# A change to a kernel

A Trainium2 kernel in raw Bass. Each change is traced through the code before it is run; then its result is given, and at the end why.

## The inputs

The reference program's inputs, by name, type and shape:

~~~text
dense_ctx: float32 [2048, 16]
ids: int32 [2048, 24]
tbl_0: float32 [125000, 16]
tbl_1: float32 [125000, 16]
tbl_2: float32 [125000, 16]
tbl_3: float32 [1250, 16]
tbl_4: float32 [12500, 16]
tbl_5: float32 [1250, 16]
tbl_6: float32 [12500, 16]
tbl_7: float32 [125000, 16]
tbl_8: float32 [125000, 16]
tbl_9: float32 [1000, 16]
tbl_10: float32 [125000, 16]
tbl_11: float32 [1250, 16]
tbl_12: float32 [12500, 16]
tbl_13: float32 [125000, 16]
tbl_14: float32 [125000, 16]
tbl_15: float32 [125000, 16]
tbl_16: float32 [125000, 16]
tbl_17: float32 [12500, 16]
tbl_18: float32 [12500, 16]
tbl_19: float32 [1000, 16]
tbl_20: float32 [125000, 16]
tbl_21: float32 [12500, 16]
tbl_22: float32 [125000, 16]
tbl_23: float32 [1000, 16]
W_top1: float32 [208, 512]
b_top1: float32 [512]
W_top2: float32 [512, 256]
b_top2: float32 [256]
W_top3: float32 [256, 1]
L0_rec_W0: float32 [576, 64]
L0_rec_W1: float32 [1536, 64]
L0_rec_W2: float32 [1536, 64]
~~~

## The kernel

This version passes the check below.

~~~python
from contextlib import ExitStack
import concourse.bass as bass
from concourse import mybir
F32 = mybir.dt.float32
BF16 = mybir.dt.bfloat16
I32 = mybir.dt.int32
U32 = mybir.dt.uint32
ALU = mybir.AluOpType
ACT = mybir.ActivationFunctionType
AX = mybir.AxisListType
B, F, D, H, DENSE = 2048, 24, 16, 64, 16
T1, T2 = 512, 256
TB = 128
TILES = B // TB
PAIRS = 2 * TILES
PB = TB // 2
COLS = PB * D
BLK = COLS // 2
BB = BLK // D
CH = COLS // 128
CB = 128 // D
PARTS = 3
KX = PARTS * F
SH = 15
SHC = 5
ONE = SHC * F
FC = F // 2
GF = FC + 1
WIDE = 7
WIDE_LOADS = [(5, 9), (9, 12)]
GP = 4
def spread_schedule():
    one = [("one", c) for c in range(3)]
    two = [("two", c) for c in range(FC)]
    by_dma, through_psum = one[2:] + two[FC - WIDE:], one[:2] + two[:FC - WIDE]
    full = [step for both in zip(by_dma, through_psum + [None]) for step in both if step]
    return full, [step for step in full if step[0] == "one"], [step for step in full if step[0] == "two"]
FULL, FIRST, LAST = spread_schedule()
PER_SLOT = len(FULL)
SPREADS = PER_SLOT - WIDE - 1
SUM_AT = 7
LAG = 1
NZ = 5
PICKS = [FC * 128, 2 * ONE, F, 128]
class Slot:
    def __init__(self, q, r, number=None):
        self.q, self.r = q, r
        n = number
        self.one = n is None or n < PAIRS
        self.two = n is None or 1 <= n <= PAIRS
        self.gram = n is None or 2 <= n
        self.steps = FULL if self.one and self.two else FIRST if self.one else LAST if self.two else []
        self.split = n != 0 and (r % 2 == 0 or n == 1) and (n is None or n <= PAIRS - 4)
        self.turn = r % 2 == 1 and (n is None or n <= PAIRS - 3)
        self.group_ends = self.gram and (r - 2) % GP == GP - 1
        self.number = n
        self.done = 0 if n == 0 else q * PER_SLOT - (PER_SLOT - 3)
        self.spreads_done = 0 if n == 0 else q * SPREADS - (SPREADS - 2)
        self.spread_at = [p for p, step in enumerate(self.steps) if step[1] < (2 if step[0] == "one" else FC - WIDE)]
    def nth(self, pos):
        return self.done + (pos + 1)
    def of(self, kind):
        return [p for p, step in enumerate(self.steps) if step[0] == kind]
    def nth_spread(self, pos):
        return self.spreads_done + (self.spread_at.index(pos) + 1)
    def place(self, pos):
        return (self.spread_at.index(pos) + (self.number != 0 and self.r % 2 == 0)) % 2
    def buffer(self, pos):
        return (pos + (3 if self.number != 0 else 0)) % NZ
assert PER_SLOT % NZ == 0 and SPREADS % 2 == 1
def tower(nc, x):
    with ExitStack() as ctx:
        def sb(name, shape, dt=F32):
            return ctx.enter_context(nc.sbuf_tensor(name, shape, dt))
        def sem(name):
            return ctx.enter_context(nc.semaphore(name))
        w0a = sb("w0a", [ONE, 3, H])
        w0b = sb("w0b", [ONE, 2, H])
        unlike = sb("unlike", [ONE, 1])
        w1 = sb("w1", [128, FC, H])
        w2 = sb("w2", [128, FC, H])
        wt1a = sb("wt1a", [2 * H, T1])
        wt1b = sb("wt1b", [H + DENSE, T1])
        wt2 = sb("wt2", [128, T1 // 128, T2])
        wt3 = sb("wt3", [128, T2 // 128])
        bt1 = sb("bt1", [128, T1 // 128])
        bt2 = sb("bt2", [128, T2 // 128])
        picks = sb("picks", [128, sum(PICKS)], BF16)
        at = [sum(PICKS[:n]) for n in range(len(PICKS) + 1)]
        spread_two = picks[0:KX, at[0]:at[1]].rearrange("k (c m) -> k c m", c=FC)
        spread_one = picks[0:KX, at[1]:at[2]].rearrange("k (c m) -> k c m", c=2)
        collect = picks[0:KX, at[2]:at[3]]
        ident = picks[:, at[3]:at[4]]
        ident_f32 = sb("ident_f32", [128, 128])
        own_row = sb("own_row", [128, CB])
        idx = sb("idx", [128, 2, F], I32)
        emb = sb("emb", [TB, 2, F, D])
        rest = sb("rest", [TB, F, D])
        parts = sb("parts", [TB, D, PARTS, F], BF16)
        x0s = sb("x0s", [KX, 2, TB * D], BF16)
        rep = sb("rep", [ONE, 2, COLS])
        prod = sb("prod", [128, NZ, 2, BLK])
        x1 = sb("x1", [128, 2, COLS])
        x2 = sb("x2", [128, BLK])
        x2t = sb("x2t", [128, CH // 2, 2, H])
        x0t = sb("x0t", [128, 2, CH, F])
        diag = sb("diag", [128, 2, CH, CB, 1 + F])
        sum1 = sb("sum1", [128, PAIRS * BB])
        gram = sb("gram", [128, GF, GP * PB])
        ahead = sb("ahead", [ONE, 2, COLS])
        wide = sb("wide", [128, 2, WIDE, COLS])
        z12 = sb("z12", [2 * H, B])
        z0d = sb("z0d", [H + DENSE, B])
        h1 = [x1[:].rearrange("p a c -> p (a c)"),
              diag[:].rearrange("p a c b f -> p (a c b f)")[:, 0:4 * 512]]
        h2 = [sb(f"h2{n}", [128, 2 * 512])[:, :] for n in range(2)] + [prod[:, n].rearrange("p b c -> p (b c)") for n in range(2)]
        y = sb("y", [128, 512])
        ps = [ctx.enter_context(nc.psum_tensor(f"spread{i}", [128, 2, BLK], F32)) for i in range(2)]
        acc1 = ctx.enter_context(nc.psum_tensor("acc1", [128, BLK], F32))
        acc2 = ctx.enter_context(nc.psum_tensor("acc2", [128, BLK], F32))
        misc = [ctx.enter_context(nc.psum_tensor(f"misc{i}", [128, BLK], F32)) for i in range(2)]
        weights_in = sem("weights_in")
        ids_in = [sem(f"ids_in{i}") for i in range(2)]
        gathered = [sem(f"gathered{i}") for i in range(2)]
        stored = sem("stored")
        w0_summed = sem("w0_summed")
        diag_ones, picks_done = sem("diag_ones"), sem("picks_done")
        hi_done, rest_done, mid_done, lo_done = sem("hi_done"), sem("rest_done"), sem("mid_done"), sem("lo_done")
        turned, turn_copied = sem("turned"), sem("turn_copied")
        rep_in = [sem(f"rep_in{i}") for i in range(2)]
        spread = sem("spread")
        multiplied = sem("multiplied")
        contracted = sem("contracted")
        acc1_summed, x1_copied, x2_copied = sem("acc1_summed"), sem("x1_copied"), sem("x2_copied")
        x0t_ready, x0t_copied = sem("x0t_ready"), sem("x0t_copied")
        diag_done = sem("diag_done")
        x2t_ready, x2t_copied = sem("x2t_ready"), sem("x2t_copied")
        gram_ready, gram_copied = sem("gram_ready"), sem("gram_copied")
        out2_ready, z12_copied, z0_copied = sem("out2_ready"), sem("z12_copied"), sem("z0_copied")
        x0_stored = sem("x0_stored")
        wide_in = [sem(f"wide_in{i}") for i in range(2)]
        mm1_ready, h1_done = sem("mm1_ready"), sem("h1_done")
        mm2_ready, h2_done = sem("mm2_ready"), sem("h2_done")
        mm3_ready, y_done = sem("mm3_ready"), sem("y_done")
        picks_f32 = prod[:].rearrange("p a b c -> p (a b c)")[:, 0:sum(PICKS)]
        loads = [
            (picks_f32, x["picks"]), (ident_f32[:, :], x["picks"][:, -128:]), (own_row[:, :], x["own_row"]),
        ]
        loads += [(w0a[:, :, :], x["w0_upper"].rearrange("(c p) o -> p c o", p=ONE)),
                  (w0b[:, :, :], x["w0_lower"].rearrange("(c p) o -> p c o", p=ONE)), (unlike[:, :], x["unlike"])]
        loads += [(w1[:, :, :], x["w1"].rearrange("(c p) o -> p c o", p=128))]
        loads += [(w2[:, :, :], x["w2"].rearrange("(c p) o -> p c o", p=128))]
        loads += [(wt1a[:, :], x["wt1"][H:3 * H, :]), (wt1b[0:H, :], x["wt1"][0:H, :]),
                  (wt1b[H:H + DENSE, :], x["wt1"][3 * H:3 * H + DENSE, :]),
                  (z0d[H:H + DENSE, :], x["dense_t"]), (wt2[:, :, :], x["wt2"].rearrange("(c p) n -> p c n", p=128)),
                  (wt3[:, :], x["wt3"]), (bt1[:, :], x["bt1"]), (bt2[:, :], x["bt2"])]
        ALL_LOADED = 16 * len(loads)
        def gathers_of(tile):
            return 16 * F * (tile // 2 + 1)
        def wide_loads(p):
            return 16 * 2 * len(WIDE_LOADS) * (p // 2 + 1)
        def rep_loads(p):
            return 16 * 2 * (p // 2 + 1)
        def load_wide(eng, half, p, parity):
            rows = x["x0_rows"][0:F].rearrange("(c h) n -> h c n", h=2)
            for first, end in WIDE_LOADS:
                src = rows[half:half + 1, first:end, bass.ds(p * COLS, COLS)].broadcast_to([H, end - first, COLS])
                eng.dma_start(wide[H * half:H * half + H, parity, first - (FC - WIDE):end - (FC - WIDE), :], src)\
                   .then_inc(wide_in[parity], 16)
        block = ctx.enter_context(nc.Block())
        @block.sync
        def _(sp):
            def fetch_ids(s, tile, before):
                sp.wait_ge(gathered[s], before)
                sp.dma_start(idx[:, s, :], x["ids"][bass.ds(tile * TB, TB), :]).then_inc(ids_in[s], 16)
            def store_x0(s, tile, gathered_value):
                sp.wait_ge(gathered[s], gathered_value)
                for first, fields in ((0, F), (F, SH - 1)):
                    rows = x["x0_rows"][first:first + fields].rearrange("f (b d) -> b f d", d=D)
                    sp.dma_start(rows[bass.ds(tile * TB, TB)], emb[:, s, 0:fields]).then_inc(x0_stored, 16)
                sp.wait_ge(x0_stored, tile * 32 + 32)
            def load_rep(p, parity):
                cols = bass.ds(p * COLS, COLS)
                src = x["x0_rows"][0:F, cols].unsqueeze(1).broadcast_to([F, SHC, COLS])
                sp.dma_start(rep[:, parity, :], src).then_inc(rep_in[parity], 16)
                src = x["x0_windows"][2 * SHC:2 * SHC + F, :, cols]
                sp.dma_start(ahead[:, parity, :], src).then_inc(rep_in[parity], 16)
            for t in range(2):
                sp.dma_start(idx[:, t, :], x["ids"][t * TB:(t + 1) * TB, :]).then_inc(ids_in[t], 16)
            for dst, src in loads:
                sp.dma_start(dst, src).then_inc(weights_in, 16)
            store_x0(0, 0, gathers_of(0))
            load_rep(0, 0)
            fetch_ids(0, 2, gathers_of(0))
            load_rep(1, 1)
            load_wide(sp, 0, 0, 0)
            load_wide(sp, 0, 1, 1)
            store_x0(1, 1, gathers_of(1))
            sp.wait_ge(multiplied, 3)
            load_rep(2, 0)
            fetch_ids(1, 3, gathers_of(1))
            def slot_loads(p, r, tile, gathered_value, ids, last):
                sp.wait_ge(multiplied, p * PER_SLOT - (PER_SLOT - 3))
                load_wide(sp, 0, p, r % 2)
                if tile is not None:
                    s = (r // 2 + 1) % 2
                    store_x0(s, tile, gathered_value)
                if not last:
                    load_rep(p + 1, (r + 1) % 2)
                if ids:
                    fetch_ids(s, tile + 2, gathered_value)
            with sp.Fori(0, (PAIRS - 8) // 4) as i:
                for j in range(4):
                    odd = j % 2 == 1
                    slot_loads(i * 4 + (2 + j), (2 + j) % 4, i * 2 + (3 + j) // 2 if odd else None,
                               i * (16 * F) + 16 * F * ((3 + j) // 4 + 1), odd, False)
            for p in range(PAIRS - 6, PAIRS):
                tile = (p + 1) // 2 if p % 2 and p < PAIRS - 1 else None
                slot_loads(p, p % 4, tile, gathers_of(tile) if tile else None, False, p == PAIRS - 1)
            sp.wait_ge(y_done, 1)
            sp.dma_start(x["out"].rearrange("(n b) a -> n (b a)", n=4), y[0:128:32, :]).then_inc(stored, 16)
            sp.wait_ge(stored, 16)
        @block.gpsimd
        def _(pool):
            def gather(s, first, last):
                for f in range(first, last):
                    nc.gpsimd.indirect_dma_start(
                        out=emb[:, s, f, :], out_offset=None, in_=x["tables"][f],
                        in_offset=bass.IndirectOffsetOnAxis(ap=idx[:, s, f:f + 1].bitcast(U32), axis=0),
                    ).then_inc(gathered[s], 16)
            def diagonals(slot):
                q, s = slot.q, (slot.r - 1) % 2
                pool.wait_ge(x0t_copied, q)
                if slot.gram:
                    pool.wait_ge(gram_ready, q * 2 - 3)
                nc.gpsimd.tensor_tensor(
                    diag[:, s, :, :, 1:1 + F], x0t[:, s, :, :].unsqueeze(2).broadcast_to([128, CH, CB, F]),
                    own_row[:, :].unsqueeze(1).unsqueeze(3).broadcast_to([128, CH, CB, F]), ALU.mult,
                ).then_inc(diag_done, 1)
            for s in range(2):
                pool.wait_ge(ids_in[s], 16)
                gather(s, 0, F)
            pool.wait_ge(weights_in, ALL_LOADED)
            for s in range(2):
                nc.gpsimd.tensor_copy(diag[:, s, :, :, 0],
                                      own_row[:, :].unsqueeze(1).broadcast_to([128, CH, CB])).then_inc(diag_ones, 1)
            def slot_work(slot, fetch):
                s, half = slot.r // 2, slot.r % 2
                if fetch and half == 0:
                    if slot.number is None:
                        ids_value, rest_value = fetch
                    else:
                        t = slot.q // 2
                        ids_value, rest_value = 16 * ((t + 2) // 2 + 1), t + 1
                    pool.wait_ge(ids_in[s], ids_value)
                    pool.wait_ge(rest_done, rest_value)
                    pool.wait_ge(x0_stored, rest_value * 32)
                if slot.two:
                    diagonals(slot)
                if fetch:
                    gather(s, *((14, F) if half else (0, 14)))
            slot_work(Slot(0, 0, 0), True)
            slot_work(Slot(1, 1, 1), True)
            with pool.Fori(0, (PAIRS - 8) // 4) as i:
                for j in range(4):
                    t0 = 1 + j // 2
                    slot_work(Slot(i * 4 + (2 + j), (2 + j) % 4),
                              (i * 16 + 16 * ((t0 + 2) // 2 + 1), i * 2 + (t0 + 1)))
            for n in range(PAIRS - 6, PAIRS + 1):
                slot_work(Slot(n, n % 4, n), n < PAIRS - 4)
        @block.scalar
        def _(act):
            copy = ACT.Copy
            def split_hi(s, gathered_value, turned_value):
                act.wait_ge(gathered[s], gathered_value)
                if turned_value is not None:
                    act.wait_ge(turned, turned_value)
                nc.scalar.activation(parts[:, :, 0, :].rearrange("p d f -> p f d"), emb[:, s, :, :], copy)\
                    .then_inc(hi_done, 1)
            def split_mid(rest_value):
                act.wait_ge(rest_done, rest_value)
                nc.scalar.activation(parts[:, :, 1, :].rearrange("p d f -> p f d"), rest[:, :, :], copy)\
                    .then_inc(mid_done, 1)
            def copy_turned(s, g, value):
                act.wait_ge(turned, value)
                nc.scalar.activation(
                    x0s[:, s, :].rearrange("k (b d) -> k d b", d=D)[:, g * 8:g * 8 + 8, :],
                    misc[g][0:KX, :].bitcast(BF16).rearrange("k (d b) -> k d b", b=TB), copy,
                ).then_inc(turn_copied, 1)
            def copy_x1(slot):
                act.wait_ge(acc1_summed, slot.q + 1)
                for blk in range(2):
                    for half in range(2):
                        c = nc.scalar.activation(x1[H * half:H * half + H, slot.r % 2, blk * BLK:(blk + 1) * BLK],
                                                 acc1[H * blk:H * blk + H, :], copy)
                c.then_inc(x1_copied, 1)
            def copy_x2(slot):
                act.wait_ge(contracted, slot.nth(slot.of("two")[-1]))
                nc.scalar.activation(x2[:, :], acc2[:, :], copy).then_inc(x2_copied, 1)
            def copy_gram(slot, part):
                q = slot.q
                act.wait_ge(gram_ready, q * 2 + (part - 3))
                cols = CH // 2 * CB
                first = (slot.r - 2) % GP * PB + part * cols
                nc.scalar.activation(
                    gram[:, :, first:first + cols].rearrange("p f (c b) -> p c b f", b=CB),
                    misc[part][:, 0:cols * GF].rearrange("p (c b f) -> p c b f", b=CB, f=GF), copy,
                ).then_inc(gram_copied, 1)
            def copy_sum1():
                z0 = z0d[0:H, :].rearrange("p (q k b) -> p k q b", k=2, b=BB)
                for k in range(2):
                    last = nc.scalar.activation(z0[:, k], sum1[H * k:H * k + H, :].rearrange("p (q b) -> p q b", b=BB), copy)
                last.then_inc(z0_copied, 1)
            def hidden1(nb):
                for m in range(T1 // 128):
                    n = nb * (T1 // 128) + m
                    act.wait_ge(mm1_ready, n + 1)
                    if m == 0 and nb >= 2:
                        act.wait_ge(mm2_ready, 2 * (nb - 1))
                    nc.scalar.activation(h1[nb % 2][:, m * 512:(m + 1) * 512], ps[n % 2][:, 0, :], ACT.Relu,
                                         bias=bt1[:, m:m + 1]).then_inc(h1_done, 1)
            def copy_out2(g):
                act.wait_ge(out2_ready, g + 1)
                for k in range(2):
                    half = GP * PB // 2
                    nc.scalar.activation(z12[H:2 * H, bass.ds(g * (GP * PB) + k * half, half)],
                                         misc[0][H * k:H * k + H, 0:half], copy)
                nc.scalar.activation(z12[0:H, bass.ds(g * (GP * PB), GP * PB)], gram[0:H, 0, :], copy)\
                    .then_inc(z12_copied, 1)
            def slot_work(slot, gathered_value, group):
                q, r = slot.q, slot.r
                tile_s = (1 if slot.number == 1 else r // 2 + 1) % 2
                if slot.two:
                    act.wait_ge(x0t_ready, q)
                    if slot.number != 1:
                        act.wait_ge(diag_done, q - 1)
                    nc.scalar.activation(x0t[:, (r - 1) % 2, :, :], misc[0][:, 0:CH * F].rearrange("p (c f) -> p c f", f=F),
                                         copy).then_inc(x0t_copied, 1)
                if slot.gram:
                    act.wait_ge(x2t_ready, q - 1)
                    nc.scalar.activation(x2t[:, :, :, :].rearrange("p c k o -> p (c k o)"), misc[1][:, :], copy)\
                        .then_inc(x2t_copied, 1)
                    if not slot.two:
                        hidden1(0)
                if slot.split:
                    T = 1 if slot.number == 1 else None
                    split_hi(tile_s, gathered_value, 2 if T else q + 2)
                if slot.gram:
                    copy_gram(slot, 0)
                    copy_gram(slot, 1)
                if slot.one and slot.number != 1:
                    if slot.number == 0:
                        act.wait_ge(rep_in[0], rep_loads(0))
                        load_wide(act, 1, 0, 0)
                        load_wide(act, 1, 1, 1)
                    else:
                        act.wait_ge(multiplied, q * PER_SLOT - (PER_SLOT - 3))
                        act.wait_ge(x0_stored, slot.tile * 32 + 32)
                        load_wide(act, 1, q, r % 2)
                if slot.split:
                    split_mid(2 if slot.number == 1 else T_of(slot))
                if slot.turn:
                    copy_turned(((r + 1) // 2) % 2, 0, q + 2)
                    copy_turned(((r + 1) // 2) % 2, 1, q + 3)
                if slot.one:
                    copy_x1(slot)
                if slot.gram and not slot.two:
                    hidden1(1)
                if slot.group_ends:
                    copy_out2(group)
                if slot.two:
                    copy_x2(slot)
            def T_of(slot):
                return slot.half + 2 if slot.half is not None else slot.q // 2 + 2
            act.wait_ge(weights_in, ALL_LOADED)
            nc.scalar.activation(picks[:, :], picks_f32, copy).then_inc(picks_done, 1)
            split_hi(0, gathers_of(0), None)
            split_mid(1)
            copy_turned(0, 0, 1)
            copy_turned(0, 1, 2)
            for n in (0, 1):
                slot = Slot(n, n, n)
                slot.half = None
                slot_work(slot, gathers_of(1), None)
            with act.Fori(0, (PAIRS - 4) // 4) as i:
                for j in range(4):
                    slot = Slot(i * 4 + (2 + j), (2 + j) % 4)
                    slot.half = slot.tile = i * 2 + (1 + j // 2)
                    slot_work(slot, i * (16 * F) + 16 * F * ((2 + j // 2) // 2 + 1), i)
            for n in range(PAIRS - 2, PAIRS + 2):
                slot = Slot(n, n % 4, n)
                slot.half, slot.tile = None, n // 2
                slot_work(slot, None, PAIRS // GP - 1)
                if n == PAIRS:
                    copy_sum1()
            hidden1(2)
            hidden1(3)
        @block.vector
        def _(dve):
            def split_rest(s, hi_value):
                dve.wait_ge(hi_done, hi_value)
                nc.vector.tensor_tensor(rest[:, :, :], emb[:, s, :, :], parts[:, :, 0, :].rearrange("p d f -> p f d"),
                                        ALU.subtract).then_inc(rest_done, 1)
            def split_lo(mid_value):
                dve.wait_ge(mid_done, mid_value)
                nc.vector.tensor_tensor(parts[:, :, 2, :].rearrange("p d f -> p f d"), rest[:, :, :],
                                        parts[:, :, 1, :].rearrange("p d f -> p f d"), ALU.subtract)\
                    .then_inc(lo_done, 1)
            def product(slot, pos, step):
                nth = slot.nth(pos)
                if slot.number is None or nth - NZ > 0:
                    dve.wait_ge(contracted, nth - NZ)
                through_psum = pos in slot.spread_at
                if through_psum:
                    dve.wait_ge(spread, slot.nth_spread(pos))
                    operand = ps[slot.place(pos)][:, :, :].rearrange("p a c -> p (a c)")
                dst = prod[:, slot.buffer(pos)]
                if step[0] == "one":
                    if pos == slot.of("one")[0]:
                        dve.wait_ge(rep_in[slot.r % 2], slot.rep_value)
                    if not through_psum:
                        operand = ahead[:, slot.r % 2, :]
                    nc.vector.tensor_tensor(dst[0:ONE].rearrange("p a c -> p (a c)"), operand[0:ONE],
                                            rep[:, slot.r % 2, :], ALU.mult).then_inc(multiplied, 1)
                else:
                    if pos == slot.of("two")[0]:
                        dve.wait_ge(x1_copied, slot.q)
                    if not through_psum:
                        if pos == min(set(slot.of("two")) - set(slot.spread_at)):
                            dve.wait_ge(wide_in[(slot.r - 1) % 2], slot.wide_value)
                        operand = wide[:, (slot.r - 1) % 2, step[1] - (FC - WIDE), :]
                    nc.vector.tensor_tensor(dst.rearrange("p a c -> p (a c)"), operand, x1[:, (slot.r - 1) % 2, :], ALU.mult).then_inc(multiplied, 1)
            def sum_x1(slot):
                dve.wait_ge(contracted, slot.nth(slot.of("one")[-1]))
                nc.vector.tensor_reduce(sum1[:, bass.ds(slot.q * BB, BB)], acc1[:, :].rearrange("p (b d) -> p b d", d=D),
                                        AX.X, ALU.add).then_inc(acc1_summed, 1)
            def slot_work(slot):
                T = None
                for pos, step in enumerate(slot.steps):
                    product(slot, pos, step)
                    if slot.split and pos == (2 if slot.number == 1 else 5):
                        split_rest(slot.split_s, slot.split_value)
                    if slot.split and pos == (6 if slot.number == 1 else 10):
                        split_lo(slot.split_value)
                    if slot.one and pos == (SUM_AT if slot.steps is FULL else 2):
                        sum_x1(slot)
            dve.wait_ge(weights_in, ALL_LOADED)
            nc.vector.scalar_tensor_tensor(w0a[:, 0, :], w0b[:, 0, :], unlike[:, 0:1], w0a[:, 0, :], ALU.mult, ALU.add)\
                .then_inc(w0_summed, 1)
            nc.vector.tensor_tensor(w0a[:, 1, :], w0a[:, 1, :], w0b[:, 1, :], ALU.add).then_inc(w0_summed, 1)
            split_rest(0, 1)
            split_lo(1)
            for n in (0, 1):
                slot = Slot(n, n, n)
                slot.split_s, slot.split_value, slot.wide_value = 1, 2, wide_loads(0)
                slot.rep_value = rep_loads(n)
                slot_work(slot)
            with dve.Fori(0, (PAIRS - 4) // 4) as i:
                for j in range(4):
                    slot = Slot(i * 4 + (2 + j), (2 + j) % 4)
                    slot.split_s = (j // 2) % 2
                    slot.split_value = i * 2 + (3 + j // 2)
                    slot.wide_value = i * (2 * wide_loads(0)) + wide_loads(1 + j)
                    slot.rep_value = i * (2 * rep_loads(0)) + rep_loads(2 + j)
                    slot_work(slot)
            for n in range(PAIRS - 2, PAIRS + 2):
                slot = Slot(n, n % 4, n)
                slot.wide_value, slot.rep_value = wide_loads(n - 1), rep_loads(n)
                slot_work(slot)
            for nb in range(4):
                for m in range(2):
                    dve.wait_ge(mm2_ready, 2 * nb + m + 1)
                    nc.vector.tensor_scalar(h2[nb][:, m * 512:(m + 1) * 512], ps[m][:, 1, :], bt2[:, m:m + 1], 0.0,
                                            ALU.add, ALU.max).then_inc(h2_done, 1)
            dve.wait_ge(mm3_ready, 1)
            nc.vector.tensor_copy(y[:, :], acc1[:, :]).then_inc(y_done, 1)
        @block.tensor
        def _(pe):
            def turn(s_group, value):
                g = s_group
                if g == 0:
                    pe.wait_ge(lo_done, value)
                dst = misc[g][0:KX, :].bitcast(BF16)
                for k in range(8):
                    m = nc.tensor.transpose(dst[:, k * TB:(k + 1) * TB],
                                            parts[:, g * 8 + k, :, :].rearrange("b p f -> b (p f)"), ident[:, :])
                m.then_inc(turned, 1)
            def spread_into(slot, pos):
                step = slot.steps[pos]
                dst = ps[slot.place(pos)]
                if step[0] == "two":
                    r = (slot.r - 1) % 4
                    base = (r % 2) * COLS
                    for blk in range(2):
                        m = nc.tensor.matmul(dst[:, blk, :], spread_two[:, step[1], :],
                                             x0s[:, r // 2, base + blk * BLK:base + (blk + 1) * BLK], start=True, stop=True)
                    m.then_inc(spread, 1)
                    return
                c = step[1]
                if c == 0 and slot.r % 2 == 0:
                    pe.wait_ge(turn_copied, slot.q + 2)
                base = (slot.r % 2) * COLS
                for blk in range(2):
                    m = nc.tensor.matmul(dst[0:ONE, blk, :], spread_one[:, c, :],
                                         x0s[:, slot.r // 2, base + blk * BLK:base + (blk + 1) * BLK], start=True, stop=True)
                m.then_inc(spread, 1)
            def contract(slot, pos):
                step, z = slot.steps[pos], prod[:, slot.buffer(pos)]
                if step[0] == "one":
                    steps = slot.of("one")
                    if pos == steps[0] and (slot.number is None or slot.number > 0):
                        pe.wait_ge(x1_copied, slot.q)
                    for blk in range(2):
                        m = nc.tensor.matmul(acc1[H * blk:H * blk + H, :], w0a[:, step[1], :], z[0:ONE, blk, :],
                                             start=pos == steps[0], stop=pos == steps[-1])
                    m.then_inc(contracted, 1)
                    return
                steps = slot.of("two")
                if pos == steps[0] and slot.number != 1:
                    pe.wait_ge(x2_copied, slot.q - 1)
                for blk in range(2):
                    m = nc.tensor.matmul(acc2[H * blk:H * blk + H, :], w1[:, step[1], :], z[:, blk, :],
                                         start=pos == steps[0], stop=pos == steps[-1])
                m.then_inc(contracted, 1)
            def gram_before(slot):
                return slot.number >= PAIRS if slot.number is not None and slot.r % 2 == 0 else slot.r % 2 == 1 and slot.number != 1
            def collect_x0t(slot):
                r = (slot.r - 1) % 4
                if gram_before(slot):
                    pe.wait_ge(gram_copied, slot.q * 2 - 5)
                for c in range(CH):
                    base = (r % 2) * COLS + c * 128
                    m = nc.tensor.matmul(misc[0][:, c * F:(c + 1) * F], x0s[:, r // 2, base:base + 128], collect[:, :],
                                         start=True, stop=True)
                m.then_inc(x0t_ready, 1)
            def turn_x2(slot):
                q = slot.q
                pe.wait_ge(x2_copied, q - 1)
                if gram_before(slot):
                    pe.wait_ge(gram_copied, q * 2 - 4)
                for c in range(CH // 2):
                    m = nc.tensor.transpose(misc[1][:, c * 128:(c + 1) * 128], x2[:, c * 128:(c + 1) * 128], ident_f32[:, :])
                m.then_inc(x2t_ready, 1)
            def gram_of(slot, part):
                q, s = slot.q, slot.r % 2
                if part == 0:
                    pe.wait_ge(x2t_copied, q - 1)
                    pe.wait_ge(diag_done, q - 1)
                    if slot.two:
                        pe.wait_ge(x0t_copied, q)
                    else:
                        pe.wait_ge(gram_copied, q * 2 - 5)
                width = CB * GF
                for c in range(CH // 2):
                    for odd in range(2):
                        ch = part * (CH // 2) + c
                        m = nc.tensor.matmul(misc[part][H * odd:H * odd + H, c * width:(c + 1) * width], x2t[:, c, part, :],
                                             diag[:, s, ch, :, FC * odd:FC * odd + GF], start=True, stop=True)
                m.then_inc(gram_ready, 1)
            def sum_group(slot):
                pe.wait_ge(gram_copied, slot.q * 2 - 2)
                if slot.turn:
                    pe.wait_ge(turn_copied, slot.q + 2)
                half = GP * PB // 2
                for c in range(FC):
                    for k in range(2):
                        m = nc.tensor.matmul(misc[0][H * k:H * k + H, 0:half], w2[:, c, :],
                                             gram[:, 1 + c, k * half:(k + 1) * half], start=c == 0, stop=c == FC - 1)
                m.then_inc(out2_ready, 1)
            def layer1(nb):
                if nb == 0:
                    pe.wait_ge(z0_copied, 1)
                if nb == 3:
                    pe.wait_ge(z12_copied, PAIRS // GP)
                cols = slice(nb * 512, (nb + 1) * 512)
                for m_ in range(4):
                    n = nb * 4 + m_
                    if n >= 2:
                        pe.wait_ge(h1_done, n - 1)
                    nc.tensor.matmul(ps[n % 2][:, 0, :], wt1a[:, m_ * 128:(m_ + 1) * 128], z12[:, cols], start=True, stop=False)
                    nc.tensor.matmul(ps[n % 2][:, 0, :], wt1b[:, m_ * 128:(m_ + 1) * 128], z0d[:, cols], start=False, stop=True)\
                        .then_inc(mm1_ready, 1)
            def slot_work(before, slot, after, lo_value, group=None):
                q = slot.q
                count = len(slot.steps)
                for pos in range(max(count, 1)):
                    if slot.steps:
                        pe.wait_ge(multiplied, slot.nth(pos))
                        if pos in slot.spread_at:
                            ahead = slot.spread_at.index(pos) + 2
                            if ahead < len(slot.spread_at):
                                spread_into(slot, slot.spread_at[ahead])
                            elif after.steps:
                                spread_into(after, after.spread_at[ahead - len(slot.spread_at)])
                    if pos < LAG and before is not None:
                        for late in ([pos] if count else range(LAG)):
                            contract(before, len(before.steps) - LAG + late)
                    if LAG <= pos < count:
                        contract(slot, pos - LAG)
                    if slot.number == 0 and pos == count - 1:
                        for late in range(LAG):
                            contract(slot, count - LAG + late)
                    if pos == 0 and slot.two:
                        collect_x0t(slot)
                    if slot.gram and pos == (1 if count else 0):
                        turn_x2(slot)
                        if not count:
                            layer1(0)
                    if slot.gram and pos == (3 if count else 0):
                        gram_of(slot, 0)
                    if slot.gram and pos == (4 if count else 0):
                        gram_of(slot, 1)
                        if not count:
                            layer1(1)
                    if slot.turn and pos == (8 if slot.number == 1 else 7):
                        if slot.gram:
                            pe.wait_ge(gram_copied, q * 2 - 3)
                        else:
                            pe.wait_ge(x0t_copied, q)
                        turn(0, lo_value)
                    if slot.turn and pos == (9 if slot.number == 1 else 8):
                        if slot.gram:
                            pe.wait_ge(gram_copied, q * 2 - 2)
                        turn(1, None)
                    if slot.group_ends and pos == (11 if count else 0):
                        sum_group(slot)
                    if slot.group_ends and count and pos == count - 1:
                        pe.wait_ge(z12_copied, group + 1)
            pe.wait_ge(weights_in, ALL_LOADED)
            pe.wait_ge(picks_done, 1)
            turn(0, 1)
            turn(1, None)
            pe.wait_ge(turn_copied, 2)
            first, second = Slot(0, 0, 0), Slot(1, 1, 1)
            for pos in first.spread_at:
                spread_into(first, pos)
            pe.wait_ge(w0_summed, 2)
            slot_work(None, first, second, None)
            slot_work(None, second, Slot(2, 2, 2), 2)
            with pe.Fori(0, (PAIRS - 4) // 4) as i:
                for j in range(4):
                    slot_work(Slot(i * 4 + (1 + j), (1 + j) % 4), Slot(i * 4 + (2 + j), (2 + j) % 4), Slot(i * 4 + (3 + j), (3 + j) % 4),
                              i * 2 + ((3 + j) // 2 + 1), i)
            for n in range(PAIRS - 2, PAIRS + 2):
                slot_work(Slot(n - 1, (n - 1) % 4, n - 1), Slot(n, n % 4, n), Slot(n + 1, (n + 1) % 4, n + 1), None, PAIRS // GP - 1)
            def layer2(nb):
                pe.wait_ge(h1_done, 4 * nb + 4)
                if nb > 0:
                    pe.wait_ge(h2_done, 2 * nb)
                for m_ in range(2):
                    for k in range(4):
                        m = nc.tensor.matmul(ps[m_][:, 1, :], wt2[:, k, m_ * 128:(m_ + 1) * 128],
                                             h1[nb % 2][:, k * 512:(k + 1) * 512], start=k == 0, stop=k == 3)
                    m.then_inc(mm2_ready, 1)
            for nb in range(4):
                layer2(nb)
                if nb + 2 < 4:
                    layer1(nb + 2)
            pe.wait_ge(h2_done, 8)
            for k in range(2):
                for nb in range(4):
                    m = nc.tensor.matmul(acc1[32 * nb:32 * nb + 32, :], wt3[:, k:k + 1].broadcast_to([128, 32]),
                                         h2[nb][:, k * 512:(k + 1) * 512], start=k == 0, stop=k == 1)
            m.then_inc(mm3_ready, 1)
def selections(np):
    row_f = np.arange(KX) % F
    two = row_f[:, None, None] == (2 * np.arange(FC)[:, None] + np.arange(128)[None, :] // H)[None]
    f, k = np.arange(ONE) // SHC, np.arange(ONE) % SHC
    one = np.stack([row_f[:, None] == (f + k + SHC * c)[None, :] % F for c in range(2)], axis=1)
    order = list(range(0, F, 2)) + list(range(1, F, 2))
    picks = np.zeros((128, sum(PICKS)), np.float32)
    picks[0:KX, 0:-128] = np.concatenate(
        [two.reshape(KX, -1), one.reshape(KX, -1), row_f[:, None] == np.array(order)[None, :]], axis=1)
    picks[:, -128:] = np.eye(128)
    own_row = np.zeros((128, CB), np.float32)
    own_row[:] = np.arange(128)[:, None] // D == np.arange(CB)[None, :]
    return {"picks": picks, "own_row": own_row, "unlike": (k > 0).astype(np.float32)[:, None]}
def unordered_pairs(np):
    c, f, k = np.meshgrid(np.arange(3), np.arange(F), np.arange(SHC), indexing="ij")
    g = (f + k + SHC * c) % F
    return (f * F + g).reshape(-1), (g * F + f)[0:2].reshape(-1)
def kernel(**inputs):
    import numpy as np
    import concourse.bacc as bacc
    from concourse.bass_utils import run_bass_kernel_spmd
    upper, lower = unordered_pairs(np)
    w0 = np.asarray(inputs["L0_rec_W0"])
    arrays = {
        "dense_t": np.ascontiguousarray(np.asarray(inputs["dense_ctx"]).T), "ids": inputs["ids"],
        "w0_upper": np.ascontiguousarray(w0[upper]), "w0_lower": np.ascontiguousarray(w0[lower]),
        "w1": inputs["L0_rec_W1"], "w2": inputs["L0_rec_W2"], "wt1": inputs["W_top1"], "wt2": inputs["W_top2"],
        "wt3": inputs["W_top3"].reshape(-1, 128).T, "bt1": inputs["b_top1"].reshape(-1, 128).T,
        "bt2": inputs["b_top2"].reshape(-1, 128).T,
    } | {f"table{f}": inputs[f"tbl_{f}"] for f in range(F)}
    arrays = {n: np.ascontiguousarray(a) for n, a in arrays.items()} | selections(np)
    nc = bacc.Bacc("TRN2", target_bir_lowering=False, num_devices=1)
    aps = {n: nc.dram_tensor(f"in_{n}", a.shape, mybir.dt.from_np(a.dtype), kind="ExternalInput").ap()
           for n, a in arrays.items()}
    aps["tables"] = [aps.pop(f"table{f}") for f in range(F)]
    stride = B * D + 1024
    aps["x0_rows"] = rows = nc.dram_tensor("x0_rows", (F + SH - 1, stride), F32, kind="Internal").ap()
    aps["x0_windows"] = bass.AP(rows.tensor, 0, [[stride, F + 2 * SHC], [stride, SHC], [1, B * D]])
    aps["out"] = nc.dram_tensor("out", (B, 1), F32, kind="ExternalOutput").ap()
    tower(nc, aps)
    r = run_bass_kernel_spmd(nc, [{f"in_{n}": a for n, a in arrays.items()}], core_ids=[0])
    return r.results[0]["out"]
~~~

## The check

Each version is built for the chip and then run in the instruction-level simulator with its race detector on. The run must end, and the outputs must be finite and agree with the reference within bounds. A version can fail by a data race, a semaphore race, a deadlock, NaN or inf, wrong values, a read of memory that it has not written, or a refusal by the build. The simulator fills memory that was never written with NaN and refuses most reads of bytes that still belong to an earlier tile.

## Change 1, to the kernel above

~~~diff
--- before.py
+++ after.py
@@ -194,8 +194,8 @@
             fetch_ids(0, 2, gathers_of(0))
             load_rep(1, 1)
             load_wide(sp, 0, 0, 0)
+            store_x0(1, 1, gathers_of(1))
             load_wide(sp, 0, 1, 1)
-            store_x0(1, 1, gathers_of(1))
             sp.wait_ge(multiplied, 3)
             load_rep(2, 0)
             fetch_ids(1, 3, gathers_of(1))
@@ -348,15 +348,13 @@
                 if slot.gram:
                     copy_gram(slot, 0)
                     copy_gram(slot, 1)
-                if slot.one and slot.number != 1:
-                    if slot.number == 0:
-                        act.wait_ge(rep_in[0], rep_loads(0))
-                        load_wide(act, 1, 0, 0)
-                        load_wide(act, 1, 1, 1)
-                    else:
+                if slot.one:
+                    if slot.number is None or slot.number > 1:
                         act.wait_ge(multiplied, q * PER_SLOT - (PER_SLOT - 3))
                         act.wait_ge(x0_stored, slot.tile * 32 + 32)
-                        load_wide(act, 1, q, r % 2)
+                    else:
+                        act.wait_ge(rep_in[slot.number], rep_loads(slot.number))
+                    load_wide(act, 1, q, r % 2)
                 if slot.split:
                     split_mid(2 if slot.number == 1 else T_of(slot))
                 if slot.turn:
@@ -438,9 +436,9 @@
                 T = None
                 for pos, step in enumerate(slot.steps):
                     product(slot, pos, step)
-                    if slot.split and pos == (2 if slot.number == 1 else 5):
+                    if slot.split and pos == (7 if slot.number == 1 else 5):
                         split_rest(slot.split_s, slot.split_value)
-                    if slot.split and pos == (6 if slot.number == 1 else 10):
+                    if slot.split and pos == (9 if slot.number == 1 else 10):
                         split_lo(slot.split_value)
                     if slot.one and pos == (SUM_AT if slot.steps is FULL else 2):
                         sum_x1(slot)
@@ -612,13 +610,13 @@
                         gram_of(slot, 1)
                         if not count:
                             layer1(1)
-                    if slot.turn and pos == (8 if slot.number == 1 else 7):
+                    if slot.turn and pos == (10 if slot.number == 1 else 7):
                         if slot.gram:
                             pe.wait_ge(gram_copied, q * 2 - 3)
                         else:
                             pe.wait_ge(x0t_copied, q)
                         turn(0, lo_value)
-                    if slot.turn and pos == (9 if slot.number == 1 else 8):
+                    if slot.turn and pos == (11 if slot.number == 1 else 8):
                         if slot.gram:
                             pe.wait_ge(gram_copied, q * 2 - 2)
                         turn(1, None)
~~~

### Trace

1. The diff, in order.
 - Hunk 1, sync queue: `store_x0(1, 1, ...)` moves above `load_wide(sp, 0, 1, 1)`. It touches emb slot 1, x0_rows, x0_stored, `wide[0:64, 1]` and wide_in[1].
 - Hunk 2, scalar queue: slot 0 issues only the pair 0 wide load. Slot 1 issues the pair 1 load after a wait on rep_in[1]. It touches `wide[64:128]`, wide_in and rep_in.
 - Hunk 3, vector queue: in slot 1 `split_rest` moves from position 2 to 7 and `split_lo` from 6 to 9. It touches rest, parts, hi_done, rest_done, mid_done and lo_done.
 - Hunk 4, tensor queue: in slot 1 `turn(0)` moves from position 8 to 10 and `turn(1)` from 9 to 11. It touches misc[0], misc[1] and turned.

2. Constants. B = 2048, TILES = 16, PAIRS = 32, COLS = 1024, BLK = 512, FC = 12, WIDE = 7. `by_dma` is one2, two5..two11 (8 steps); `through_psum` is one0, one1, two0..two4 (7 steps). FULL is: 0 one2, 1 one0, 2 two5, 3 one1, 4 two6, 5 two0, 6 two7, 7 two1, 8 two8, 9 two2, 10 two9, 11 two3, 12 two10, 13 two4, 14 two11. PER_SLOT = 15, SPREADS = 7, and a full slot has `spread_at` = [1, 3, 5, 7, 9, 11, 13]. Slot 0 has three steps; slot 1 starts with done = 15 - 12 = 3.

3. Hunk 1. Can the pair 1 wide load read columns not yet stored? Pair 1 needs columns 1024..2047. Tile 0 covers 0..2047, and `store_x0(0, 0, ...)` ended with x0_stored >= 32 before either load. Tile 1 writes columns 2048..4095, so the two are disjoint. The store waits for gathered[1] >= 384, which the pool queue supplies from `gather(s, 0, F)` after ids_in alone. Nothing here closes a cycle.

4. Hunk 2, counts. `wide_loads(0)` and `wide_loads(1)` are both 64. Each parity gets two DMAs of 16 from sync and two from scalar, that is 64. Slot 0 gives parity 0 and slot 1 gives parity 1 (`load_wide(act, 1, q, r % 2)` with q = r = 1), so totals are unchanged. From slot 2 on, the branch is the former one.

5. Hunk 2, ordering. Scalar in slot 1 waits rep_in[1] >= 32. `load_rep(1, 1)` posts exactly 2 × 16 after tile 0 was stored, so the x0_rows bytes are written. Could the increments of `load_rep(3, 1)` meet that wait? They follow multiplied >= 18, the end of slot 1's products. Vector reaches that only after `split_lo` waited for mid_done 2, and scalar posts mid_done 2 after its rep_in wait. The new wait therefore comes before the later increments. The first reader of wide parity 1 is slot 2, with its own wait for 64.

6. Hunk 3. Vector in slot 1 does `split_rest` after product 7, waiting hi_done 2. Scalar posts that after gathered[1] >= 384 and turned >= 2, both reached before slot 1's turn. `sum_x1` also runs after position 7 and needs only the contraction of position 3. Scalar's `split_mid(2)` then needs rest_done 2, posted at position 7. `split_lo` follows product 9 and waits mid_done 2. Those handshakes complete: hi, rest, mid, lo. The pool's next gather into emb slot 1 requires rest_done 2, which still comes after the read.

7. Hunk 4, `turn(0)` at position 10. Tensor has waited multiplied >= 3 + 11 = 14, then x0t_copied >= 1, then lo_done >= 2. Vector issued `split_lo` before product 10, so lo_done 2 arrives. This turn raises turned from 2 to 3. Scalar performs `copy_turned(1, 0, 3)`, and turn_copied becomes 3 (the prologue's two copies gave 2). The half completes.

8. Hunk 4, `turn(1)` at position 11. What precedes it at that position on the tensor queue? The loop body starts with `pe.wait_ge(multiplied, slot.nth(pos))`, then:
 `ahead = slot.spread_at.index(pos) + 2`
 For pos = 11 the index is 5 and ahead is 7. `ahead < len(slot.spread_at)` is 7 < 7, false, so the call is `spread_into(after, after.spread_at[0])`. For slot 1 `after` is `Slot(2, 2, 2)`, with full steps, and its position 1 is ("one", 0).

9. Inside that call, `if c == 0 and slot.r % 2 == 0` holds: c = 0, r = 2. It waits `pe.wait_ge(turn_copied, slot.q + 2)`, value 4. Who makes the fourth increment? Prologue: two. Slot 0: `turn` is false as r = 0. Slot 1: `copy_turned(1, 0, 3)` and `copy_turned(1, 1, 4)`. The fourth is the latter, and it waits turned >= 4. turned is 2 after the prologue and 3 after position 10; the fourth comes only from `turn(1, None)`, now at position 11.

10. Is `turn(1)` before the spread within position 11? No: the `spread_into` branch stands at the top of the body, and the `if slot.turn and pos == (11 ...)` branch stands after the contractions. The tensor program waits for turn_copied 4 before it can issue the transposes that lead to it. No other place increments turned or turn_copied early: scalar is itself waiting at turned >= 4 and cannot reach slot 2.

11. Does the placement before the edit avoid it? `turn(1)` at position 9 precedes position 11, so the wait is for something already issued. In looped slots with r odd it remains at 8, again before 11. Only slot 1 changes, and it runs once on every execution. The extra distance to LAG = 1 plays no part.

12. Could a fault be met sooner? Steps 3 to 7 leave the new DMA reads and the parts writes ordered. misc[0] at `turn(0)` is guarded by x0t_copied 1. Vector can at most run on to product 14 or stop on spread or contracted counts; it cannot help turned. No wrong read appears before the stop.

13. Weighing. Hunks 1, 2 and 3 keep their counts and orders. Hunk 4 puts the second transposition group of tile 1 behind a tensor wait that needs that group's copy. The cycle is tensor (turn_copied 4) to scalar (turned 4) to tensor, independent of timing. The forecast is a hang in slot 1, position 11.

Verdict before the run: it deadlocks (chance of passing: 2 in 100).

### Result

The version deadlocked.

~~~text
DeadlockException: Deadlock detected!
simulate(): machine quiescent with 46 timeline(s) still parked — deadlock:
  core 0 I-136: parked on SemWait { wait: SyncWait { sync_type: semaphore, id: 118, ant_name: Some("multiplied"), wait_mode: sem_ge_reg, wait_value: None, wait_reg: Some("SP_tmp_133") }, receive_overhead_ns: 0 }
  core 0 I-1955: parked on SemWait { wait: SyncWait { sync_type: semaphore, id: 114, ant_name: Some("turn_copied"), wait_mode: sem_ge_imm, wait_value: Some(4), wait_reg: None }, receive_overhead_ns: 29 }
  core 0 I-3052: parked on SemWait { wait: SyncWait { sync_type: semaphore, id: 124, ant_name: Some("x0t_copied"), wait_mode: sem_
~~~

## Trying a fix

Steps 8 to 10 found it: I-1955 is the tensor wait `turn_copied` >= 4, while the increment needs slot 1's `turn(1, None)` at position 11. That call must precede position 11's spread. Position 10, after `turn(0)`, suffices; the message is cut after `x0t_copied`.

~~~diff
--- before.py
+++ after.py
@@ -617,5 +617,5 @@
                             pe.wait_ge(x0t_copied, q)
                         turn(0, lo_value)
-                    if slot.turn and pos == (11 if slot.number == 1 else 8):
+                    if slot.turn and pos == (10 if slot.number == 1 else 8):
                         if slot.gram:
                             pe.wait_ge(gram_copied, q * 2 - 2)
~~~

At position 10 both groups are issued, raising `turned` to 3 and 4, so scalar can post `turn_copied` 4 before tensor needs it at position 11. The prologue already issues the two groups back to back into separate `misc` tensors. `misc[1]` has no other writer in slot 1. The moved loads and later `split_lo` have not been proved by a finished run; their counts agree, so a hidden race is the smaller risk. Chance of passing: 93 in 100.

The patched version passed the check.

The pass confirms that issuing both groups at position 10 ends the deadlock, and that the reordered store, the per-slot wide loads and the split at positions 7 and 9 finish cleanly together; no hunk was run alone, and the patched version was not run on a chip. This is a cure: it adds no wait. It gives up the step of one position between the two `turn` calls.

## Why change 1 failed

The rule comes from the code: one queue runs in program order, so a wait may not stand before work of the same queue without which its count cannot be reached, directly or through another queue. Before the change `turn(1, None)` at position 9 protected slot 1, and looped slots use position 8. A chip would hang too: the Trainium skill's page on debugging hangs lists unsatisfiable semaphore waits as a cause.

The trace in hindsight. Steps 8 to 10 hold and decided the case: they place slot 2's first spread before `turn(1)` within position 11. Step 12 says Vector "can at most run on to product 14"; the recount agrees, since product 14 needs contracted 13 and the contraction of position 9 gives it. The patched version keeps the reordered store, the per-slot wide loads and the split at positions 7 and 9, so its pass supports steps 3 to 6 in the simulator. Step 7 also fits the pass, as `turn(0)` stays at position 10. No step leaned on an unseen line.

To carry over. When a producer moves to a later position in a software-pipelined loop, find the position where the same queue first prefetches for the next slot, and check each wait in that prefetch: whatever work of that same queue its count depends on, directly or through another queue, must be issued earlier, counting the order of branches within one position.
